# Shortening the hand-over from attention to the long convolution: last probability residual, second-to-last attention transpose copy, early outer products and the last skip product

A Trainium2 kernel in raw Bass, reviewed for correctness before it was run.

## The reference

~~~python
import numpy as np
import jax
import jax.numpy as jnp
def _softmax(x, axis=-1):
    return jax.nn.softmax(x, axis=axis)
def _gelu(x):
    return jax.nn.gelu(x, approximate=True)
def _silu(x):
    return jax.nn.silu(x)
def _sigmoid(x):
    return jax.nn.sigmoid(x)
def _layernorm(x, axis=-1, eps=1e-05):
    m = jnp.mean(x, axis=axis, keepdims=True)
    v = jnp.var(x, axis=axis, keepdims=True)
    return (x - m) / jnp.sqrt(v + eps)
def _scatter_add(tgt, idx, src, axis=0):
    return tgt.at[idx].add(src)
def _segment_sum(src, seg, n):
    return jax.ops.segment_sum(src, seg, n)
kernel_name = 'mk_decoder_preln_d1_seqx_r8_f0275c'
def setup_inputs(seed: int=0):
    np.random.seed(seed)
    _w = jnp.asarray
    def _rec_inputs():
        import jax
        import jax.numpy as jnp
        _rk = jax.random.key(seed)
        x = -0.0002928 + 1 * jax.random.normal(jax.random.fold_in(_rk, 1), (8, 128, 256), jnp.float32)
        _lenS = 128 - jax.random.randint(jax.random.fold_in(_rk, 7), (8,), 0, max(1, 128 // 4) + 1, jnp.int32)
        _lenS2 = 128 - jax.random.randint(jax.random.fold_in(_rk, 8), (8,), 0, max(1, 128 // 4) + 1, jnp.int32)
        fside_S2_0 = -0.00337071 + 1.01897 * jax.random.normal(jax.random.fold_in(_rk, 11), (128,), jnp.float32)
        _ctx_2048P = jax.random.normal(jax.random.fold_in(_rk, 12), (8, 16, 256), jnp.float32)
        _ctx_2048c = jax.random.dirichlet(jax.random.fold_in(_rk, 512), 0.3 * jnp.ones((16,), jnp.float32), (8, 128))
        _ctx_2048t = jnp.einsum('bsk,bkd->bsd', _ctx_2048c, _ctx_2048P)
        _ctx_2048t = _ctx_2048t * jax.lax.rsqrt(jnp.mean(jnp.square(_ctx_2048t)) + 1e-12) * 0.953939
        ctx_2048 = 0.000675642 + 1.00031 * (_ctx_2048t + 0.3 * jax.random.normal(jax.random.fold_in(_rk, 612), (8, 128, 256), jnp.float32))
        return (x, fside_S2_0, ctx_2048)
    x, fside_S2_0, ctx_2048 = _rec_inputs()
    def _L0_attn_setup():
        import jax, jax.numpy as jnp
        import numpy as np
        D_MODEL = 256
        N_HEADS = 16
        N_KV_HEADS = 4
        HEAD_DIM = D_MODEL // N_HEADS
        ROPE_BASE = 10000.0
        def _rope_tables(T, head_dim):
            half = head_dim // 2
            theta = 1.0 / ROPE_BASE ** (jnp.arange(half, dtype=jnp.float32) / half)
            m = jnp.arange(T, dtype=jnp.float32)
            freqs = jnp.outer(m, theta)
            return (jnp.cos(freqs), jnp.sin(freqs))
        def _apply_rope(x, cos, sin):
            half = x.shape[-1] // 2
            x1, x2 = (x[..., :half], x[..., half:])
            cos = cos[None, None, :, :]
            sin = sin[None, None, :, :]
            return jnp.concatenate([x1 * cos - x2 * sin, x1 * sin + x2 * cos], axis=-1)
        key = jax.random.key(seed)
        ks = jax.random.split(key, 5)
        B, T = (4, 256)
        x = jax.random.normal(ks[0], (B, T, D_MODEL), dtype=jnp.float32)
        Wq = jax.random.normal(ks[1], (D_MODEL, N_HEADS * HEAD_DIM), dtype=jnp.float32) * 0.02
        Wk = jax.random.normal(ks[2], (D_MODEL, N_KV_HEADS * HEAD_DIM), dtype=jnp.float32) * 0.02
        Wv = jax.random.normal(ks[3], (D_MODEL, N_KV_HEADS * HEAD_DIM), dtype=jnp.float32) * 0.02
        Wo = jax.random.normal(ks[4], (N_HEADS * HEAD_DIM, D_MODEL), dtype=jnp.float32) * (0.02 / np.sqrt(2.0))
        return {'x': x, 'Wq': Wq, 'Wk': Wk, 'Wv': Wv, 'Wo': Wo}
    _L0_attn_all = _L0_attn_setup()
    _L0_attn_in = {k: v for k, v in _L0_attn_all.items() if k in ('Wq', 'Wk', 'Wv', 'Wo')}
    del _L0_attn_all
    def _L0_xattn_setup():
        import jax, jax.numpy as jnp
        import numpy as np
        key = jax.random.key(seed)
        ks = jax.random.split(key, 5)
        B, D, L, NH = (2, 128, 256, 8)
        H = D // NH
        return {'v': jax.random.normal(ks[0], (B, D, L), jnp.float32), 'k': jax.random.normal(ks[1], (H, L), jnp.float32) * 0.1, 'bias': jax.random.normal(ks[2], (D,), jnp.float32), 'x1': jax.random.normal(ks[3], (B, D, L), jnp.float32), 'x2': jax.random.normal(ks[4], (B, D, L), jnp.float32), 'num_heads': NH}
    _L0_xattn_all = _L0_xattn_setup()
    _L0_xattn_in = {k: v for k, v in _L0_xattn_all.items() if k in ('k',)}
    del _L0_xattn_all
    def _L0_ffn_setup():
        import jax, jax.numpy as jnp
        import numpy as np
        D_MODEL = 256
        D_FF = 1024
        GSIZE = 64
        ACT_BITS = 8
        QB = 2 ** (ACT_BITS - 1) - 1
        EPS = 1e-05
        def _ste(x, q):
            return x + jax.lax.stop_gradient(q - x)
        def _quant_weight_1b(w):
            scale = jnp.mean(jnp.abs(w))
            return _ste(w, jnp.sign(w) * scale)
        def _quant_act(x):
            shp = x.shape
            xg = x.reshape(shp[:-1] + (shp[-1] // GSIZE, GSIZE))
            s = jnp.clip(jnp.max(jnp.abs(xg), axis=-1, keepdims=True), EPS, None)
            q = jnp.round(jnp.clip(xg * (QB / s), -QB, QB)) * (s / QB)
            return _ste(x, q.reshape(shp))
        def _bitlinear(x, w):
            return _quant_act(x) @ _quant_weight_1b(w).T
        key = jax.random.key(seed)
        kx, k1, k2, k3 = jax.random.split(key, 4)
        x = jax.random.normal(kx, (4, 256, D_MODEL), dtype=jnp.float32)
        w1 = jax.random.normal(k1, (D_FF, D_MODEL), dtype=jnp.float32) * 0.02
        w2 = jax.random.normal(k2, (D_FF, D_MODEL), dtype=jnp.float32) * 0.02
        w3 = jax.random.normal(k3, (D_MODEL, D_FF), dtype=jnp.float32) * 0.02
        return {'x': x, 'w1': w1, 'w2': w2, 'w3': w3}
    _L0_ffn_all = _L0_ffn_setup()
    _L0_ffn_in = {k: v for k, v in _L0_ffn_all.items() if k in ('w1', 'w2', 'w3')}
    del _L0_ffn_all
    return {'x': x, 'fside_S2_0': fside_S2_0, 'ctx_2048': ctx_2048, 'L0_attn_Wq': _L0_attn_in['Wq'], 'L0_attn_Wk': _L0_attn_in['Wk'], 'L0_attn_Wv': _L0_attn_in['Wv'], 'L0_attn_Wo': _L0_attn_in['Wo'], 'L0_xattn_k': _L0_xattn_in['k'], 'L0_ffn_w1': _L0_ffn_in['w1'], 'L0_ffn_w2': _L0_ffn_in['w2'], 'L0_ffn_w3': _L0_ffn_in['w3']}
def reference(x, fside_S2_0, ctx_2048, L0_attn_Wq, L0_attn_Wk, L0_attn_Wv, L0_attn_Wo, L0_xattn_k, L0_ffn_w1, L0_ffn_w2, L0_ffn_w3):
    import jax
    import jax.numpy as jnp
    def _L0_attn_ref(x, Wq, Wk, Wv, Wo):
        import jax, jax.numpy as jnp
        import numpy as np
        D_MODEL = 256
        N_HEADS = 16
        N_KV_HEADS = 4
        HEAD_DIM = D_MODEL // N_HEADS
        ROPE_BASE = 10000.0
        def _rope_tables(T, head_dim):
            half = head_dim // 2
            theta = 1.0 / ROPE_BASE ** (jnp.arange(half, dtype=jnp.float32) / half)
            m = jnp.arange(T, dtype=jnp.float32)
            freqs = jnp.outer(m, theta)
            return (jnp.cos(freqs), jnp.sin(freqs))
        def _apply_rope(x, cos, sin):
            half = x.shape[-1] // 2
            x1, x2 = (x[..., :half], x[..., half:])
            cos = cos[None, None, :, :]
            sin = sin[None, None, :, :]
            return jnp.concatenate([x1 * cos - x2 * sin, x1 * sin + x2 * cos], axis=-1)
        B, T, C = x.shape
        groups = N_HEADS // N_KV_HEADS
        q = (x @ Wq).reshape(B, T, N_HEADS, HEAD_DIM).transpose(0, 2, 1, 3)
        k = (x @ Wk).reshape(B, T, N_KV_HEADS, HEAD_DIM).transpose(0, 2, 1, 3)
        v = (x @ Wv).reshape(B, T, N_KV_HEADS, HEAD_DIM).transpose(0, 2, 1, 3)
        cos, sin = _rope_tables(T, HEAD_DIM)
        q = _apply_rope(q, cos, sin)
        k = _apply_rope(k, cos, sin)
        k = jnp.repeat(k, groups, axis=1)
        v = jnp.repeat(v, groups, axis=1)
        scale = 1.0 / np.sqrt(HEAD_DIM)
        scores = jnp.einsum('bhqd,bhkd->bhqk', q, k) * scale
        pos = jnp.arange(T)
        dist = jnp.minimum(pos[None, :] - pos[:, None], 0).astype(jnp.float32)
        slopes = 2.0 ** (-8.0 * jnp.arange(1, N_HEADS + 1, dtype=jnp.float32) / N_HEADS)
        alibi = slopes[:, None, None] * dist[None, :, :]
        scores = scores + alibi[None]
        causal = pos[None, :] > pos[:, None]
        scores = jnp.where(causal[None, None], -jnp.inf, scores)
        weights = jax.nn.softmax(scores, axis=-1)
        out = jnp.einsum('bhqk,bhkd->bhqd', weights, v)
        out = out.transpose(0, 2, 1, 3).reshape(B, T, N_HEADS * HEAD_DIM)
        return out @ Wo
    def _L0_xattn_ref(v, k, bias, x1, x2, num_heads):
        import jax, jax.numpy as jnp
        import numpy as np
        B, D, L = v.shape
        H = D // num_heads
        fft_size = 2 * L
        vr = v.reshape(B, H, num_heads, L)
        x1r = x1.reshape(B, H, num_heads, L)
        x2r = x2.reshape(B, H, num_heads, L)
        kv = vr[:, :, :, None, :] * x2r[:, :, None, :, :]
        k_f = jnp.fft.rfft(k.astype(jnp.float32), n=fft_size)
        y = jnp.fft.irfft(jnp.fft.rfft(kv, n=fft_size) * k_f[None, :, None, None, :], n=fft_size)[..., :L]
        skip = bias.astype(jnp.float32).reshape(H, num_heads)[None, :, :, None, None]
        y = y + kv * skip
        out = jnp.einsum('bhijl,bhil->bhjl', y, x1r)
        return out.reshape(B, D, L)
    def _L0_ffn_ref(x, w1, w2, w3):
        import jax, jax.numpy as jnp
        import numpy as np
        D_MODEL = 256
        D_FF = 1024
        GSIZE = 64
        ACT_BITS = 8
        QB = 2 ** (ACT_BITS - 1) - 1
        EPS = 1e-05
        def _ste(x, q):
            return x + jax.lax.stop_gradient(q - x)
        def _quant_weight_1b(w):
            scale = jnp.mean(jnp.abs(w))
            return _ste(w, jnp.sign(w) * scale)
        def _quant_act(x):
            shp = x.shape
            xg = x.reshape(shp[:-1] + (shp[-1] // GSIZE, GSIZE))
            s = jnp.clip(jnp.max(jnp.abs(xg), axis=-1, keepdims=True), EPS, None)
            q = jnp.round(jnp.clip(xg * (QB / s), -QB, QB)) * (s / QB)
            return _ste(x, q.reshape(shp))
        def _bitlinear(x, w):
            return _quant_act(x) @ _quant_weight_1b(w).T
        h = jax.nn.silu(_bitlinear(x, w1)) * _bitlinear(x, w2)
        return _bitlinear(h, w3)
    x = x + _L0_attn_ref(_layernorm(x, axis=-1), L0_attn_Wq, L0_attn_Wk, L0_attn_Wv, L0_attn_Wo)
    x = x + _L0_xattn_ref(_layernorm(x, axis=-1), L0_xattn_k, fside_S2_0, ctx_2048, ctx_2048, 8)
    x = x + _L0_ffn_ref(_layernorm(x, axis=-1), L0_ffn_w1, L0_ffn_w2, L0_ffn_w3)
    return x
_drawn_inputs = setup_inputs
def setup_inputs(seed=0):
    import zlib
    import numpy as np
    out = dict(_drawn_inputs(seed))
    spreads = {}
    factors = {'L0_attn_Wq': 8.0, 'L0_attn_Wk': 8.0, 'L0_ffn_w1': 8.0, 'L0_ffn_w2': 8.0, 'L0_ffn_w3': 8.0}
    for name, (base, spread) in spreads.items():
        noise = np.random.default_rng([zlib.crc32(name.encode()), seed]).standard_normal(out[name].shape)
        drawn = base * np.exp(spread * noise) if base else spread * noise
        out[name] = jnp.asarray(drawn.astype(out[name].dtype))
    for name, factor in factors.items():
        out[name] = (out[name] * factor).astype(out[name].dtype)
    return out
~~~

## The kernel before

This version passed the check below.

Parts that the change does not touch are left out, as marked.

~~~python
import concourse.bass as bass
import concourse.mybir as mybir
from contextlib import ExitStack
F32 = mybir.dt.float32
BF16 = mybir.dt.bfloat16
F16 = mybir.dt.float16
I8 = mybir.dt.int8
ALU = mybir.AluOpType
ACT = mybir.ActivationFunctionType
AX = mybir.AxisListType
P = 128
B = 8
C = 256
CK = C // P
NH, NKV, HD = 16, 4, 16
GRP = NH // NKV
QKW = (NH + NKV) * HD
QKVW = QKW + NKV * HD
PARTS = 6
AUG = 6
STK = PARTS * HD + AUG
VP = 3
VA = HD + 1
NV = 5
NRING = 4
G, NI = 16, 8
U = 4
FF = 1024
FK = FF // P
QG = 64
QB = 127.0
LN_EPS = 1e-5
Q_EPS = 1e-5
T_COS, T_SIN, T_ID, T_MASK, T_AUG, T_SEL = 0, QKW, 2 * QKW, 2 * QKW + P, 2 * QKW + 2 * P, 2 * QKW + 2 * P + (NH + NKV) * AUG
T_END = T_SEL + NH
# ... lines 36 to 38 left out
def decoder_layer(nc, x, ctx_t, skip, filt, wqkv, wo, w1t, w2t, w3t, table, out):
    with ExitStack() as stack:
        def sb(name, shape, dt=F32):
            return stack.enter_context(nc.sbuf_tensor(name, shape, dt))
        sems = {}
        def sem(name):
            if name not in sems:
                sems[name] = stack.enter_context(nc.semaphore(name))
# ... lines 47 to 75 left out
        nmT = sb("nmT", [P, 2, P], BF16)
        pT = sb("pT", [P, NH, P])
        pTh = sb("pTh", [P, 2, NH, P], F16)
        pTl = sb("pTl", [P, 2, NH, P], F16)
        osum = sb("osum", [P, 2, NH, VA])
        rl = sb("rl", [P, 2, NH])
# ... lines 82 to 87 left out
        vn = sb("vn", [P, 2, C])
        cT = sb("cT", [P, CK, B, P])
        skip_b = sb("skip_b", [P, P])
        skc = sb("skc", [P, CK, B, P])
        vT = sb("vT", [P, CK, B, P])
        wsk = sb("wsk", [P, CK, B, G])
        toep = sb("toep", [P, U, C])
        kv = sb("kv", [P, 2, CK, B, NI, NI])
        z = sb("z", [P, 2, CK, B, NI, NI])
        oT = sb("oT", [P, CK, B, P])
        w1f = sb("w1f", [P, CK, FF])
# ... lines 99 to 105 left out
        NX, NF = C // QG, FF // QG
# ... lines 107 to 121 left out
        xlo = sb("xlo", [P, 2, CK, P], F16)
        gate = pT[:, :, :].rearrange("p (u h) t -> p u (h t)", u=2)
        hid = pTh[:, :, :, :].rearrange("p u h t -> p (u h t)").bitcast(F32).rearrange("p (u f) -> p u f", u=2)
        hq = kv[:, :, :, :, :, :].rearrange("p u k b i j -> p u (k b i j)")
        ham = sb("ham", [P, 2, NF])
        hrc = sb("hrc", [P, 2, NF])
# ... lines 128 to 139 left out
        ring = stack.enter_context(nc.psum_tensor("ring", [P, NRING, 512], F32))
        pq = stack.enter_context(nc.psum_tensor("pq", [P, 2 * 512], BF16))
        pt = stack.enter_context(nc.psum_tensor("pt", [P, 512], F32))
        pproj = stack.enter_context(nc.psum_tensor("pproj", [P, 512], F32))
        pacc = stack.enter_context(nc.psum_tensor("pacc", [P, 512], F32))
# ... lines 145 to 148 left out
        def repeat(t):
            return t[:, :].rearrange("p (o k) -> p o k", o=1).broadcast_to([P, GRP, P])
        def conv_bank(b):
            return ring[:, b, :] if b < NRING else pt
        def over(t, n):
            return t.rearrange("p (g o) -> p g o", o=1).broadcast_to([P, t.shape[1], n])
        @block.sync
        def _(sp):
# ... lines 157 to 160 left out
            sp.dma_start(wo_s[:, :, :], wo.rearrange("(k p) n -> p k n", p=P)).then_inc(sem("wo_in"), 16)
            sp.dma_start(skip_b[:, :], skip.rearrange("(o d) -> o d", o=1).broadcast_to([P, P])).then_inc(sem("skip_in"), 16)
            sp.dma_start(cT[:, :, :, :].rearrange("p k b d -> p k (b d)"),
                         ctx_t.rearrange("(k p) n -> p k n", p=P)).then_inc(sem("ctx_in"), 16)
            for name, w, dst in (("w1_in", w1t, w1f), ("w2_in", w2t, w2f), ("w3_in", w3t, w3f)):
# ... lines 166 to 168 left out
            with sp.Fori(1, G // U) as n:
                for u in range(U):
                    sp.wait_ge(sem("conv_done"), n * (CK * U) + CK * (u + 1 - U))
                    src = filt[bass.ds(n * U + u, 1), :, :].rearrange("o p c -> (o p) c")
                    sp.dma_start(toep[:, u, :], src).then_inc(sem(f"toep_in{u}"), 16)
            for b in range(B):
# ... lines 175 to 179 left out
        def _(pe):
# ... lines 181 to 223 left out
            def scores(b, r):
                u = b % 2
                pe.wait_ge(sem(f"qT_ready{r}"), b + 1)
                pe.wait_ge(sem("kT_ready"), b + 1)
                if b == 0 and r == 0:
                    pe.wait_ge(sem("consts_ready"), 3)
                if b >= 1:
                    pe.wait_ge(sem("exp_done"), 2 * (b - 1) + r + 1)
                for j in range(2):
                    g = 2 * r + j
# ... lines 234 to 237 left out
                                  start=False, stop=(i == GRP - 1))
                last.then_inc(sem("scores_ps"), 1)
            def t_m(b):
                u = b % 2
                pe.wait_ge(sem("nm_ready"), 2 * (b + 1))
                pt_free(pe)
                tr(pt_bf[:, 0:P], nm_parts[:, u, :], ident_bf[:, :]).then_inc(sem("nmT_ps"), 1)
                pt_owner("nmT_ready", b + 1)
            def scores_t(b, r):
                u = b % 2
                if r == 0:
                    pe.wait_ge(sem("nmT_ready"), b + 1)
                pe.wait_ge(sem("max_done"), 2 * b + r + 1)
                for j in range(2):
                    g = 2 * r + j
                    bank = ring[:, g, :]
                    mm(bank, mask_bf[:, :], repeat(ident_bf), start=True, stop=False)
                    mm(bank, kT[0:STK, u, g, :], qT[0:STK, u, g * GRP:(g + 1) * GRP, :], start=False, stop=False)
                    for i in range(GRP):
                        last = mm(bank[:, i * P:(i + 1) * P], sel_bf[:, g * GRP + i, :], nmT[:, u, :],
                                  start=False, stop=(i == GRP - 1))
                last.then_inc(sem("scoresT_ps"), 1)
            def values(b, r):
                u = b % 2
                if r == 0:
                    pe.wait_ge(sem("vhi_ready"), b + 1)
                    pe.wait_ge(sem("vmid_ready"), b + 1)
                    pe.wait_ge(sem("vlow_ready"), b + 1)
                    if b >= 1:
                        pe.wait_ge(sem("x2_ready"), b)
                else:
                    pe.wait_ge(sem("raw_ready"), min(b + 5, B))
                pe.wait_ge(sem("pl_ready"), 2 * b + r + 1)
                bank = (pacc, pproj)[r]
                for i in range(8):
                    h = 8 * r + i
                    for part in (pTh, pTl):
                        last = mm(bank[:, i * VP * VA:(i + 1) * VP * VA], part[:, u, h, :],
                                  vaug[:, b % NV, h // GRP, :, :].rearrange("p c d -> p (c d)"),
                                  start=(part is pTh), stop=(part is pTl))
                last.then_inc(sem("values_ps"), 1)
            def t_a(b):
                u = b % 2
                pe.wait_ge(sem("at_ready"), b + 1)
                for k in range(CK):
                    last = tr(pacc[:, k * P:(k + 1) * P], at[:, u, k * P:(k + 1) * P], ident)
                last.then_inc(sem("atT_ps"), 1)
            def project(b):
                u = b % 2
                pe.wait_ge(sem("atT_ready"), b + 1)
                if b == 0:
                    pe.wait_ge(sem("wo_in"), 16)
                for k in range(CK):
                    last = mm(pacc[:, 0:C], atT[:, u, k, :], wo_s[:, k, :], start=(k == 0), stop=(k == CK - 1))
                last.then_inc(sem("proj_ps"), 1)
            def t_v(b):
                u = b % 2
                pe.wait_ge(sem("vn_ready"), b + 1)
                pt_free(pe)
                for k in range(CK):
                    last = tr(pt[:, k * P:(k + 1) * P], vn[:, u, k * P:(k + 1) * P], ident)
                last.then_inc(sem("vT_ps"), 1)
                pt_owner("vT_ready", b + 1)
            pe.wait_ge(sem("table_in"), 16)
            t_x(0)
# ... lines 303 to 340 left out
            t_v(B - 1)
            pe.wait_ge(sem("exp_done"), 2 * B)
            def conv(n, u, later):
                pe.wait_ge(sem(f"toep_in{u}"), n * 16 + 16)
                pe.wait_ge(sem("kv_ready"), n * (CK * U) + CK * (u + 1))
                if later:
                    pe.wait_ge(sem("z_ready"), n * (CK * U) + CK * (u - 1))
                kvu = kv[:, u % 2, :, :, :, :].rearrange("p k b i j -> p k (b i j)")
                mm(ring[:, 2 * (u % 2) + 1, :], toep[:, u, P:C], kvu[:, 0, :], start=True, stop=False)
                mm(ring[:, 2 * (u % 2) + 1, :], toep[:, u, 0:P], kvu[:, 1, :], start=False, stop=True)\
# ... lines 351 to 374 left out
            def t_xq(b):
                u = b % 2
                pe.wait_ge(sem("xq_ready"), b + 1)
                if b == 0:
                    pe.wait_ge(sem("vT_ready"), B)
                pt_free(pe)
                for k in range(CK):
# ... lines 382 to 391 left out
            def up(b, m):
                u = b % 2
                pe.wait_ge(sem("xlo_ready"), b + 1)
                if b == 0:
                    pe.wait_ge(sem("signs_ready"), 3)
                    pe.wait_ge(sem("x3_ready"), 2 * (m + 1))
                else:
                    pe.wait_ge(sem(("gate_ready", "hid_ready")[m]), b)
                w = (w1s, w2s)[m]
# ... lines 401 to 408 left out
            def t_h(b):
                u = b % 2
                pe.wait_ge(sem("hq_ready"), b + 1)
                if b >= 1:
                    pe.wait_ge(sem("hlo_ready"), 2 * b)
                else:
                    pe.wait_ge(sem("qT_ready1"), B)
                    pe.wait_ge(sem("raw_ready"), B)
# ... lines 417 to 462 left out
        def _(act):
# ... lines 464 to 478 left out
            def v_hi(b):
# ... lines 480 to 482 left out
                if b >= NV:
                    act.wait_ge(sem("values_ps"), 2 * (b - NV + 1))
                copy(vaug[:, b % NV, :, 0, 0:HD], split(raw[:, b % 2, QKW:QKVW], NKV)).then_inc(sem("vhi_ready"), 1)
            def v_mid(b):
                act.wait_ge(sem("vrest_ready"), b + 1)
                copy(vaug[:, b % NV, :, 1, 0:HD], vrest[:, b % 2, :, :]).then_inc(sem("vmid_ready"), 1)
            def hi_parts(b):
# ... lines 490 to 498 left out
                dst = qk[u][:, 0:NH, 0:3 * HD].rearrange("p h (s d) -> p h s d", s=3)
                copy(dst, q.rearrange("p h (o d) -> p h o d", o=1).broadcast_to([P, NH, 3, HD])).then_inc(sem("hi_ready"), 1)
                kd = qk[u][:, NH:NH + NKV, :]
                copy(kd[:, :, 0:HD], k).then_inc(sem("hi_ready"), 1)
                copy(kd[:, :, 3 * HD:4 * HD], k).then_inc(sem("k_hi_ready"), 1)
                copy(kd[:, :, 5 * HD:6 * HD], k).then_inc(sem("k_hi_ready"), 1)
            def mids(b):
# ... lines 506 to 509 left out
                dst = qk[u][:, 0:NH, 3 * HD:5 * HD].rearrange("p h (s d) -> p h s d", s=2)
                copy(dst, q.rearrange("p h (o d) -> p h o d", o=1).broadcast_to([P, NH, 2, HD]))\
                    .then_inc(sem("mid_ready"), 1)
                kd = qk[u][:, NH:NH + NKV, :]
# ... lines 514 to 527 left out
            def exps(b, r):
                u = b % 2
                act.wait_ge(sem("scoresT_ps"), 2 * b + r + 1)
                if b >= 2:
                    act.wait_ge(sem("values_ps"), 2 * (b - 2) + r + 1)
                src = ring[:, 2 * r:2 * r + 2, :].rearrange("p g t -> p (g t)")
                nc.scalar.activation(pTh[:, u, 8 * r:8 * r + 8, :].rearrange("p h t -> p (h t)"), src, ACT.Exp)\
                    .then_inc(sem("ph_ready"), 1)
                if b >= 1:
                    act.wait_ge(sem("pl_ready"), 2 * (b - 1) + r + 1)
                nc.scalar.activation(pT[:, 8 * r:8 * r + 8, :].rearrange("p h t -> p (h t)"), src, ACT.Exp)\
                    .then_inc(sem("exp_done"), 1)
            def e_a(b):
                u = b % 2
                act.wait_ge(sem("atT_ps"), b + 1)
# ... lines 543 to 545 left out
            def e_v(b):
                act.wait_ge(sem("vT_ps"), b + 1)
                copy(vT[:, :, b, :], pt[:, 0:C].rearrange("p (k t) -> p k t", k=CK)).then_inc(sem("vT_ready"), 1)
            e_x(0)
            e_qkv(0)
            v_hi(0)
            e_x(1)
            hi_parts(0)
            e_qkv(1)
            mids(0)
            v_hi(1)
            v_mid(0)
            e_x(2)
            e_k(0)
            hi_parts(1)
            mids(1)
            v_mid(1)
            e_qkv(2)
            e_m(0)
            v_hi(2)
            exps(0, 0)
            e_k(1)
            exps(0, 1)
            e_x(3)
            v_mid(2)
            hi_parts(2)
            e_qkv(3)
            v_hi(3)
            for s in range(1, B + 2):
                at_step(e_x, s + 3)
                at_step(mids, s + 1)
                at_step(hi_parts, s + 2)
                at_step(e_v, s - 3)
                at_step(e_m, s)
                at_step(e_qkv, s + 3)
                at_step(v_hi, s + 3)
                at_step(exps, s, 0)
                at_step(e_k, s + 1)
                at_step(exps, s, 1)
                at_step(e_a, s - 1)
                at_step(v_mid, s + 2)
            e_v(B - 1)
            for n, (name, src, dst) in enumerate((("w1_in", w1f, w1s), ("w2_in", w2f, w2s), ("w3_in", w3f, w3s))):
                act.wait_ge(sem(name), 16)
                if n:
                    act.wait_ge(sem("asum_ready"), n)
                flat = src[:, :, :].rearrange("p k n -> p (k n)")
                nc.scalar.activation(wabs[:, :], flat, ACT.Abs, accum_out=asum[:, n:n + 1]).then_inc(sem("asum_ready"), 1)
                nc.scalar.activation(dst[:, :, :].rearrange("p k n -> p (k n)"), flat, ACT.Sign).then_inc(sem("signs_ready"), 1)
            def e_xq(b):
                u = b % 2
                act.wait_ge(sem("xqT_ps"), b + 1)
                if b >= 2:
                    act.wait_ge(sem("up_ps"), b - 1)
                copy(xhi[:, u, :, :].rearrange("p k t -> p (k t)"), pt[:, 0:C]).then_inc(sem("xhi_ready"), 1)
            def silu(b):
                u = b % 2
                act.wait_ge(sem("gate_ps"), b + 1)
                if b == 0:
                    act.wait_ge(sem("sw_ready"), 1)
                if b >= 2:
                    act.wait_ge(sem("hid_ready"), b - 1)
                nc.scalar.activation(gate[:, u, :], ring[:, 0:2, :].rearrange("p g t -> p (g t)"), ACT.Silu,
                                     scale=sw[:, 0:1]).then_inc(sem("gate_ready"), 1)
            def round_h(b):
                u = b % 2
                act.wait_ge(sem("hscaled"), b + 1)
                if b >= 2:
                    act.wait_ge(sem("hq_ready"), b - 1)
                copy(hi8[:, u, :], hv[:, u, :]).then_inc(sem("hround_ready"), 1)
            def e_h(b, j):
                u = b % 2
# ... lines 618 to 654 left out
        def _(v):
            V = nc.vector
            tt, ts = V.tensor_tensor, V.tensor_scalar
            def wait(name, value):
                v.wait_ge(sem(name), value)
# ... lines 660 to 675 left out
            def norm1(b):
                u = b % 2
                wait("rs1_ready", min(b, 2) + 1)
                if b >= 2:
                    wait("xnT_ps", b - 1)
                ts(xn[:, u, :], xs[:, b, :], mv1[:, b, 0:1], rs1[:, b:b + 1], ALU.subtract, ALU.mult)\
                    .then_inc(sem("xn_ready"), 1)
            def rope(b):
# ... lines 684 to 686 left out
                if b >= 2:
                    wait("hi_ready", 2 * (b - 1))
                    wait("k_hi_ready", 2 * (b - 1))
                tt(rot[:, u, :], rot_a[:, :], rot_b[:, :], ALU.add).then_inc(sem("rot_ready"), 1)
            def rests(b):
                u = b % 2
                wait("hi_ready", 2 * (b + 1))
                tt(split(rest[:, u, :], NH + NKV), split(rot[:, u, :], NH + NKV), qk[u][:, :, 0:HD], ALU.subtract)\
                    .then_inc(sem("rest_ready"), 1)
            def lows(b):
                u = b % 2
                wait("mid_ready", 2 * (b + 1))
                r = split(rest[:, u, :], NH + NKV)
                tt(qk[u][:, 0:NH, 5 * HD:6 * HD], r[:, 0:NH, :], qk[u][:, 0:NH, 3 * HD:4 * HD], ALU.subtract)\
                    .then_inc(sem("low_ready"), 1)
                tt(qk[u][:, NH:NH + NKV, 2 * HD:3 * HD], r[:, NH:NH + NKV, :], qk[u][:, NH:NH + NKV, HD:2 * HD],
                   ALU.subtract).then_inc(sem("low_ready"), 1)
            def e_q(b, r):
                u = b % 2
                wait("qT_ps", 2 * b + r + 1)
                if b >= 2:
                    wait("scoresT_ps", 2 * (b - 1))
                V.tensor_copy(qT[0:STK, u, 8 * r:8 * r + 8, :].rearrange("p h t -> p (h t)"), pq[0:STK, :])\
                    .then_inc(sem(f"qT_ready{r}"), 1)
            def maxima(b, r):
                u = b % 2
                wait("scores_ps", 2 * b + r + 1)
                if b >= 2 and r == 0:
                    wait("nm_ready", 2 * (b - 1))
                V.tensor_reduce(nmax[:, u, 8 * r:8 * r + 8],
                                ring[:, 2 * r:2 * r + 2, :].rearrange("p g (i k) -> p (g i) k", i=GRP),
                                AX.X, ALU.max, negate=True).then_inc(sem("max_done"), 1)
                if r == 0:
                    return
                wait("max_done", 2 * (b + 1))
                if b >= 2:
                    wait("nmT_ps", b - 1)
                if b == 0:
                    wait("nm_zeroed", 1)
                V.tensor_copy(nm_parts[:, u, 0:NH], nmax[:, u, :]).then_inc(sem("nm_ready"), 1)
                wait("nm_ready", 2 * b + 1)
                tt(nm_parts[:, u, NH:2 * NH], nmax[:, u, :], nm_parts[:, u, 0:NH], ALU.subtract).then_inc(sem("nm_ready"), 1)
            def sum_values(b, r):
                u = b % 2
                wait("values_ps", 2 * b + r + 1)
                V.tensor_reduce(osum[:, u, 8 * r:8 * r + 8, :],
                                (pacc, pproj)[r][:, 0:8 * VP * VA].rearrange("p (h c d) -> p h d c", h=8, c=VP),
                                AX.X, ALU.add).then_inc(sem("osum_ready"), 1)
            def normalise(b):
                u = b % 2
                wait("osum_ready", 2 * (b + 1))
                V.reciprocal(rl[:, u, :], osum[:, u, :, HD]).then_inc(sem("rl_ready"), 1)
                wait("rl_ready", b + 1)
                if b >= 2:
                    wait("atT_ps", b - 1)
                tt(split(at[:, u, :], NH), osum[:, u, :, 0:HD], over(rl[:, u, :], HD), ALU.mult).then_inc(sem("at_ready"), 1)
            def residual2(b):
                u = b % 2
                wait("proj_ps", b + 1)
                tt(xs[:, b, :], pacc[:, 0:C], xs[:, b, :], ALU.add).then_inc(sem("x2_ready"), 1)
                wait("x2_ready", b + 1)
                V.bn_stats(st2[:, u, :], xs[:, b, :]).then_inc(sem("st2_ready"), 1)
                wait("st2_ready", b + 1)
                V.bn_aggr(mv2[:, u, :], st2[:, u, :]).then_inc(sem("mv2_ready"), 1)
                wait("mv2_ready", b + 1)
                ts(ve2[:, u:u + 1], mv2[:, u, 1:2], LN_EPS, None, ALU.add).then_inc(sem("ve2_ready"), 1)
            def norm2(b):
                u = b % 2
                wait("rs2_ready", b + 1)
                if b >= 2:
                    wait("vT_ps", b - 1)
                ts(vn[:, u, :], xs[:, b, :], mv2[:, u, 0:1], rs2[:, u:u + 1], ALU.subtract, ALU.mult)\
                    .then_inc(sem("vn_ready"), 1)
            stats1(0)
            wait("table_in", 16)
# ... lines 762 to 765 left out
            for u in range(2):
                V.tensor_copy(qk[u][:, :, PARTS * HD:STK], aug).then_inc(sem("aug_ready"), 1)
            norm1(1)
            V.tensor_copy(mask_bf[:, :], tab[:, T_MASK:T_MASK + P]).then_inc(sem("consts_ready"), 1)
            V.tensor_copy(sel_bf[:, :, :], over(tab[:, T_SEL:T_SEL + NH], P)).then_inc(sem("consts_ready"), 1)
            ts(neg_ident_bf[:, :], ident, -1.0, None, ALU.mult).then_inc(sem("neg_ready"), 1)
            stats1_rest()
            rope(0)
            norm1(2)
            rests(0)
            lows(0)
            e_q(0, 0)
            e_q(0, 1)
            rope(1)
            maxima(0, 0)
            rests(1)
            norm1(3)
            maxima(0, 1)
            lows(1)
            norm1(4)
            rope(2)
            e_q(1, 0)
            e_q(1, 1)
            maxima(1, 0)
            rests(2)
            norm1(5)
            maxima(1, 1)
            rope(3)
            for s in range(1, B + 2):
                if s > 1:
                    at_step(maxima, s, 1)
                at_step(residual2, s - 2)
                at_step(lows, s + 1)
                at_step(norm1, s + 5)
                at_step(sum_values, s - 1, 0)
                at_step(rests, s + 2)
                at_step(rope, s + 3)
                at_step(sum_values, s - 1, 1)
                at_step(normalise, s - 1)
                at_step(e_q, s + 1, 0)
                at_step(norm2, s - 2)
                at_step(e_q, s + 1, 1)
                at_step(maxima, s + 1, 0)
            wait("skv_ready", B)
            for k in range(CK):
                V.tensor_reduce(wsk[:, k, :, :].rearrange("p b g -> p (b g)"),
                                skc[:, k, :, :].rearrange("p b (g i) -> p (b g) i", i=NI), AX.X, ALU.add)\
                    .then_inc(sem("wsk_ready"), 1)
            def gate_and_sum(n, u, later):
                chans = bass.ds(n * (U * NI) + u * NI, NI)
                order = (1, 0)
                for i, k in enumerate(order):
                    wait("conv_done", n * (CK * U) + (CK * u + i + 1))
                    y = ring[:, 2 * (u % 2) + k, :].rearrange("p (b i j) -> p b i j", b=B, i=NI)
                    ci = cT[:, k, :, chans].rearrange("p b (i o) -> p b i o", o=1).broadcast_to([P, B, NI, NI])
                    tt(z[:, u % 2, k, :, :, :], y, ci, ALU.mult).then_inc(sem("z_ready"), 1)
                for i, k in enumerate(order):
                    wait("z_ready", n * (CK * U) + (CK * u + i + 1))
                    V.tensor_reduce(oT[:, k, :, chans], z[:, u % 2, k, :, :, :].rearrange("p b i j -> p b j i"),
                                    AX.X, ALU.add).then_inc(sem("oT_ready"), 1)
            for u in range(U):
                gate_and_sum(0, u, u >= 2)
            with v.Fori(1, G // U) as n:
                for u in range(U):
                    gate_and_sum(n, u, True)
            wait("sw_ps", 1)
            V.tensor_copy(sw[:, :], pacc[:, 0:3]).then_inc(sem("sw_ready"), 1)
            def residual3(b):
                u = b % 2
                wait("conv_ps", b + 1)
                tt(xs[:, b, :], conv_bank(b)[:, 0:C], xs[:, b, :], ALU.add).then_inc(sem("x3_ready"), 1)
                wait("x3_ready", b + 1)
                V.bn_stats(st3[:, u, :], xs[:, b, :]).then_inc(sem("st3_ready"), 1)
# ... lines 839 to 842 left out
            def scales_x(b):
# ... lines 844 to 848 left out
                wait("x_rc", b + 1)
                tt(split(xv[:, u, :], NX), split(x3n[:, u, :], NX), over(xrc[:, u, :], QG), ALU.mult)\
                    .then_inc(sem("xscaled"), 1)
            def scales(am, rc, sc, src, groups, name, b):
# ... lines 853 to 855 left out
                wait(name + "_amax", b + 1)
                ts(sc[:, u, :], am[:, u, :], Q_EPS, 1.0 / QB, ALU.max, ALU.mult).then_inc(sem(name + "_sc"), 1)
                wait(name + "_sc", b + 1)
                V.reciprocal(rc[:, u, :], sc[:, u, :]).then_inc(sem(name + "_rc"), 1)
            def hidden(b):
# ... lines 861 to 865 left out
                V.scalar_tensor_tensor(hid[:, u, :], ring[:, 2:4, :].rearrange("p g t -> p (g t)"), sw[:, 1:2],
                                       gate[:, u, :], ALU.mult, ALU.mult).then_inc(sem("hid_ready"), 1)
                wait("hid_ready", b + 1)
                scales(ham, hrc, hsc, hid, NF, "h", b)
# ... lines 870 to 872 left out
            def dequant_x(b):
# ... lines 874 to 877 left out
                V.scalar_tensor_tensor(split(xq[:, u, :], NX), split(xv[:, u, :], NX), -QB, over(xsc[:, u, :], QG),
                                       ALU.max, ALU.mult).then_inc(sem("xq_ready"), 1)
            def dequant_h(b):
                u = b % 2
# ... lines 882 to 885 left out
                V.scalar_tensor_tensor(split(hq[:, u, :], NF), split(hi8[:, u, :], NF), -QB, over(hrel[:, u, :], QG),
                                       ALU.max, ALU.mult).then_inc(sem("hq_ready"), 1)
            def result(b):
                u = b % 2
                wait("down_ps", b + 1)
                wait("hout_ready", b + 1)
                if b >= 2:
                    wait(f"out_stored{u}", 16 * (b // 2))
                V.scalar_tensor_tensor(res[:, u, :], pacc[:, 0:C], hout[:, b:b + 1], xs[:, b, :], ALU.mult, ALU.add)\
                    .then_inc(sem("out_ready"), 1)
            wait("sw_ready", 1)
# ... lines 897 to 914 left out
        def _(gp):
            Q = nc.gpsimd
# ... lines 917 to 925 left out
            def rsqrt1(b):
                gp.wait_ge(sem("ve1_ready"), b + 1)
                which = slice(b, b + 1) if b < 2 else slice(2, B)
                Q.tensor_tensor(rs1[:, which], ve1[:, which], half_neg[:, which], ALU.pow).then_inc(sem("rs1_ready"), 1)
            def v_rest(b):
# ... lines 931 to 933 left out
                Q.tensor_tensor(vrest[:, b % 2, :, :], split(raw[:, b % 2, QKW:QKVW], NKV), vaug[:, b % NV, :, 0, 0:HD],
                                ALU.subtract).then_inc(sem("vrest_ready"), 1)
            def v_low(b):
                gp.wait_ge(sem("vmid_ready"), b + 1)
                Q.tensor_tensor(vaug[:, b % NV, :, 2, 0:HD], vrest[:, b % 2, :, :], vaug[:, b % NV, :, 1, 0:HD],
                                ALU.subtract).then_inc(sem("vlow_ready"), 1)
            def p_low(b, r):
                u = b % 2
                gp.wait_ge(sem("exp_done"), 2 * b + r + 1)
                if b >= 2:
                    gp.wait_ge(sem("values_ps"), 2 * (b - 2) + r + 1)
                heads = slice(8 * r, 8 * r + 8)
                Q.tensor_tensor(pTl[:, u, heads, :], pT[:, heads, :], pTh[:, u, heads, :], ALU.subtract)\
                    .then_inc(sem("pl_ready"), 1)
            def terms(b):
                u = b % 2
# ... lines 950 to 952 left out
                if b >= 1:
                    gp.wait_ge(sem("rot_ready"), b)
                Q.tensor_tensor(rot_a[:, :], raw[:, u, 0:QKW], tab[:, T_COS:T_COS + QKW], ALU.mult)\
                    .then_inc(sem("cos_terms"), 1)
                rv = raw[:, u, 0:QKW].rearrange("p (h s d) -> p h s d", s=2, d=HD // 2)
                tv = tab[:, T_SIN:T_SIN + QKW].rearrange("p (h s d) -> p h s d", s=2, d=HD // 2)
                ov = rot_b[:, :].rearrange("p (h s d) -> p h s d", s=2, d=HD // 2)
                for s in range(2):
                    Q.tensor_tensor(ov[:, :, s, :], rv[:, :, 1 - s, :], tv[:, :, s, :], ALU.mult)\
                        .then_inc(sem("sin_terms"), 1)
            def skip_sum(b):
                if b == 0:
                    gp.wait_ge(sem("ctx_in"), 16)
                    gp.wait_ge(sem("skip_in"), 16)
                Q.tensor_tensor(skc[:, :, b, :], cT[:, :, b, :],
                                skip_b[:, :].rearrange("p (o d) -> p o d", o=1).broadcast_to([P, CK, P]),
                                ALU.mult).then_inc(sem("skc_ready"), 1)
                gp.wait_ge(sem("vT_ready"), b + 1)
                gp.wait_ge(sem("skc_ready"), b + 1)
                Q.tensor_tensor(skc[:, :, b, :], skc[:, :, b, :], vT[:, :, b, :], ALU.mult).then_inc(sem("skv_ready"), 1)
            def rsqrt2(b):
                u = b % 2
                gp.wait_ge(sem("ve2_ready"), b + 1)
                if b >= 2:
                    gp.wait_ge(sem("vn_ready"), b - 1)
                Q.tensor_tensor(rs2[:, u:u + 1], ve2[:, u:u + 1], half_neg[:, 0:1], ALU.pow).then_inc(sem("rs2_ready"), 1)
            rsqrt1(0)
            rsqrt1(1)
            terms(0)
            v_rest(0)
            rsqrt1(2)
            terms(1)
            v_rest(1)
            v_low(0)
            v_low(1)
            terms(2)
            v_rest(2)
            p_low(0, 0)
            p_low(0, 1)
            terms(3)
            v_rest(3)
            for s in range(1, B + 4):
                at_step(v_low, s + 1)
                at_step(terms, s + 3)
                at_step(v_rest, s + 3)
                at_step(skip_sum, s - 3)
                at_step(rsqrt2, s - 2)
                at_step(p_low, s, 0)
                at_step(p_low, s, 1)
            def outer(n, u, later):
                ch = bass.ds(n * (U * NI) + u * NI, NI)
                if later:
                    gp.wait_ge(sem("conv_done"), n * (CK * U) + CK * (u - 1))
                for k in range(CK):
                    vi = vT[:, k, :, ch].rearrange("p b (i o) -> p b i o", o=1).broadcast_to([P, B, NI, NI])
                    cj = cT[:, k, :, ch].rearrange("p b (o j) -> p b o j", o=1).broadcast_to([P, B, NI, NI])
                    Q.tensor_tensor(kv[:, u % 2, k, :, :, :], vi, cj, ALU.mult).then_inc(sem("kv_ready"), 1)
                if not later and u == 0:
                    gp.wait_ge(sem("wsk_ready"), CK)
                for k in range(CK):
                    Q.tensor_tensor(skc[:, k, :, ch], cT[:, k, :, ch],
                                    wsk[:, k, :, bass.ds(n * U + u, 1)].broadcast_to([P, B, NI]), ALU.mult)\
                        .then_inc(sem("skip_ready"), 1)
            for u in range(U):
                outer(0, u, u >= 2)
            with gp.Fori(1, G // U) as n:
                for u in range(U):
                    outer(n, u, True)
            gp.wait_ge(sem("eps_ready"), 2)
            def rsqrt3(b):
                u = b % 2
                gp.wait_ge(sem("mv3_ready"), b + 1)
                if b >= 2:
                    gp.wait_ge(sem("x3n_ready"), b - 1)
                Q.tensor_tensor(ve3[:, u:u + 1], mv3[:, u, 1:2], ln_eps[:, :], ALU.add).then_inc(sem("ve3_ready"), 1)
                Q.tensor_tensor(nmean[:, u:u + 1], zero[:, :], mv3[:, u, 0:1], ALU.subtract).then_inc(sem("nmean_ready"), 1)
                gp.wait_ge(sem("ve3_ready"), b + 1)
                Q.tensor_tensor(rs3[:, u:u + 1], ve3[:, u:u + 1], half_neg[:, 0:1], ALU.pow).then_inc(sem("rs3_ready"), 1)
                gp.wait_ge(sem("rs3_ready"), b + 1)
                gp.wait_ge(sem("nmean_ready"), b + 1)
                Q.tensor_tensor(nb3[:, u:u + 1], nmean[:, u:u + 1], rs3[:, u:u + 1], ALU.mult).then_inc(sem("nb3_ready"), 1)
            def scale_h(b):
                u = b % 2
                gp.wait_ge(sem("h_rc"), b + 1)
                if b >= 2:
                    gp.wait_ge(sem("hround_ready"), b - 1)
                Q.tensor_tensor(split(hv[:, u, :], NF), split(hid[:, u, :], NF), over(hrc[:, u, :], QG), ALU.mult)\
                    .then_inc(sem("hscaled"), 1)
            def relative_h(b):
                u = b % 2
                gp.wait_ge(sem("hinv_ready"), b + 1)
                gp.wait_ge(sem("htop_ready"), b + 1)
                if b >= 2:
                    gp.wait_ge(sem("hq_ready"), b - 1)
                Q.tensor_tensor(hrel[:, u, :], hsc[:, u, :], hinv[:, u:u + 1].broadcast_to([P, NF]), ALU.mult)\
                    .then_inc(sem("hrel_ready"), 1)
                Q.tensor_tensor(hout[:, b:b + 1], htop[:, u:u + 1], sw[:, 2:3], ALU.mult).then_inc(sem("hout_ready"), 1)
            rsqrt3(0)
            rsqrt3(1)
# ... lines 1052 to 1056 left out
def _tables(np):
# ... lines 1058 to 1062 left out
    for h in range(NH + NKV):
        f = np.float32(HD ** -0.5 if h < NH else 1.0)
        c = T_COS + h * HD
        t[:, c:c + half], t[:, c + half:c + HD] = cos * f, cos * f
# ... lines 1067 to 1092 left out
def kernel(x, fside_S2_0, ctx_2048, L0_attn_Wq, L0_attn_Wk, L0_attn_Wv, L0_attn_Wo, L0_xattn_k,
# ... lines 1094 to 1111 left out
    aps = {n: nc.dram_tensor(n, a.shape, F32, kind="ExternalInput").ap() for n, a in arrays.items()}
    out = nc.dram_tensor("out", (B, P, C), F32, kind="ExternalOutput").ap()
# ... lines 1114 to 1117 left out
~~~

## The change

The change shortens the stretch between the last sequence's attention and the first convolution matmuls. The last fp16 probability residual moves from GpSimd to the Vector engine under its own semaphore, and the Scalar engine copies the second-to-last attention transpose before the last pair of exponentials. GpSimd starts the first two channel groups' outer products on seven of the eight sequences and adds the eighth once its `vT` arrives. The last skip product moves behind those products, so the convolution can start sooner.

~~~diff
--- before.py
+++ after.py
@@ -266,9 +266,12 @@
                     if b >= 1:
                         pe.wait_ge(sem("x2_ready"), b)
                 else:
                     pe.wait_ge(sem("raw_ready"), min(b + 5, B))
-                pe.wait_ge(sem("pl_ready"), 2 * b + r + 1)
+                if b == B - 1 and r == 1:
+                    pe.wait_ge(sem("last_pl_ready"), 1)
+                else:
+                    pe.wait_ge(sem("pl_ready"), 2 * b + r + 1)
                 bank = (pacc, pproj)[r]
                 for i in range(8):
                     h = 8 * r + i
                     for part in (pTh, pTl):
@@ -580,10 +583,13 @@
                 at_step(e_qkv, s + 3)
                 at_step(v_hi, s + 3)
                 at_step(exps, s, 0)
                 at_step(e_k, s + 1)
+                if s == B - 1:
+                    e_a(s - 1)
                 at_step(exps, s, 1)
-                at_step(e_a, s - 1)
+                if s != B - 1:
+                    at_step(e_a, s - 1)
                 at_step(v_mid, s + 2)
             e_v(B - 1)
             for n, (name, src, dst) in enumerate((("w1_in", w1f, w1s), ("w2_in", w2f, w2s), ("w3_in", w3f, w3s))):
                 act.wait_ge(sem(name), 16)
@@ -725,8 +731,13 @@
                     wait("nm_zeroed", 1)
                 V.tensor_copy(nm_parts[:, u, 0:NH], nmax[:, u, :]).then_inc(sem("nm_ready"), 1)
                 wait("nm_ready", 2 * b + 1)
                 tt(nm_parts[:, u, NH:2 * NH], nmax[:, u, :], nm_parts[:, u, 0:NH], ALU.subtract).then_inc(sem("nm_ready"), 1)
+            def last_p_low():
+                wait("exp_done", 2 * B)
+                wait("values_ps", 2 * (B - 3) + 2)
+                tt(pTl[:, (B - 1) % 2, 8:NH, :], pT[:, 8:NH, :], pTh[:, (B - 1) % 2, 8:NH, :], ALU.subtract)\
+                    .then_inc(sem("last_pl_ready"), 1)
             def sum_values(b, r):
                 u = b % 2
                 wait("values_ps", 2 * b + r + 1)
                 V.tensor_reduce(osum[:, u, 8 * r:8 * r + 8, :],
@@ -794,8 +805,10 @@
             for s in range(1, B + 2):
                 if s > 1:
                     at_step(maxima, s, 1)
                 at_step(residual2, s - 2)
+                if s == B:
+                    last_p_low()
                 at_step(lows, s + 1)
                 at_step(norm1, s + 5)
                 at_step(sum_values, s - 1, 0)
                 at_step(rests, s + 2)
@@ -990,30 +1003,44 @@
             p_low(0, 0)
             p_low(0, 1)
             terms(3)
             v_rest(3)
-            for s in range(1, B + 4):
+            for s in range(1, B + 3):
                 at_step(v_low, s + 1)
                 at_step(terms, s + 3)
                 at_step(v_rest, s + 3)
                 at_step(skip_sum, s - 3)
                 at_step(rsqrt2, s - 2)
                 at_step(p_low, s, 0)
-                at_step(p_low, s, 1)
+                if s < B - 1:
+                    at_step(p_low, s, 1)
+            def products(n, u, k, seqs, name):
+                ch = bass.ds(n * (U * NI) + u * NI, NI)
+                shape = [P, seqs.stop - seqs.start, NI, NI]
+                vi = vT[:, k, seqs, ch].rearrange("p b (i o) -> p b i o", o=1).broadcast_to(shape)
+                cj = cT[:, k, seqs, ch].rearrange("p b (o j) -> p b o j", o=1).broadcast_to(shape)
+                Q.tensor_tensor(kv[:, u % 2, k, seqs, :, :], vi, cj, ALU.mult).then_inc(sem(name), 1)
             def outer(n, u, later):
-                ch = bass.ds(n * (U * NI) + u * NI, NI)
                 if later:
                     gp.wait_ge(sem("conv_done"), n * (CK * U) + CK * (u - 1))
-                for k in range(CK):
-                    vi = vT[:, k, :, ch].rearrange("p b (i o) -> p b i o", o=1).broadcast_to([P, B, NI, NI])
-                    cj = cT[:, k, :, ch].rearrange("p b (o j) -> p b o j", o=1).broadcast_to([P, B, NI, NI])
-                    Q.tensor_tensor(kv[:, u % 2, k, :, :, :], vi, cj, ALU.mult).then_inc(sem("kv_ready"), 1)
-                if not later and u == 0:
-                    gp.wait_ge(sem("wsk_ready"), CK)
+                    for k in range(CK):
+                        products(n, u, k, slice(0, B), "kv_ready")
+                skip_share(n, u)
+            def skip_share(n, u):
+                ch = bass.ds(n * (U * NI) + u * NI, NI)
                 for k in range(CK):
                     Q.tensor_tensor(skc[:, k, :, ch], cT[:, k, :, ch],
                                     wsk[:, k, :, bass.ds(n * U + u, 1)].broadcast_to([P, B, NI]), ALU.mult)\
                         .then_inc(sem("skip_ready"), 1)
+            for u in range(2):
+                for k in range(CK):
+                    products(0, u, k, slice(0, B - 1), "kv_begun")
+            gp.wait_ge(sem("vT_ready"), B)
+            for u in range(2):
+                for k in range(CK):
+                    products(0, u, k, slice(B - 1, B), "kv_ready")
+            skip_sum(B - 1)
+            gp.wait_ge(sem("wsk_ready"), CK)
             for u in range(U):
                 outer(0, u, u >= 2)
             with gp.Fori(1, G // U) as n:
                 for u in range(U):
~~~

## The check

The check is the build for the chip, then a run in the instruction-level simulator with its race detector on. The run must end, and the outputs must be finite and agree with the reference within bounds. The ways it can end:

A. it passes
B. a data race: two accesses to the same memory (SBUF, PSUM or DRAM) that nothing orders, a PSUM bank conflict among them
C. a semaphore race: a wait that different increments can meet, or an increment or clear that is not ordered with a wait and can change what the wait sees
D. deadlock or hang: instructions wait on each other for ever, whether the build finds the cycle, the simulator stops, or the run times out
E. NaN or inf turns up in an output or on the way
F. wrong values: finite, but they differ from the reference by more than the check allows
G. a read of memory that was never written or still holds another tile's data, or an access out of bounds
H. the build refuses the kernel: no space, an operand or instruction that the hardware rules do not allow, or a check of the builder such as low-precision accumulation
I. the chip stops the program with an error

## The review, before the run

**Last residual on the Vector engine.** `last_p_low` waits for `exp_done` 16, so `pT` and `pTh` of (7,1) are written. It also waits for `values_ps` 12, so `values(5,1)`, the last reader of that `pTl` half, is done. `pl_ready` now ends at 15. The largest visible waits on it are 15 in `values(7,0)` and 14 in `exps(7,1)`. `values(7,1)` takes `last_pl_ready`. A leftover wait for 16 in unseen lines would hang, but none is visible. Safe.

**Order on the Vector engine.** `residual2(6)` comes before `last_p_low`. It needs `project(6)`, not `exps(7,1)`. `maxima(7,1)` ran one step earlier, so `scores_t(7,1)` and `exps(7,1)` can proceed. No cycle.

**`e_a(6)` ahead of `exps(7,1)`.** It needs `t_a(6)`. `values(7,0)` waits for `x2_ready` 7, so `t_a(6)` and `project(6)` must precede it on the tensor engine. There is no `scores(8)` that needs `exp_done` in between. Safe.

**`kv` counts.** The four last-sequence products raise `kv_ready` to 2 and then 4, which is what `conv(0,0)` and `conv(0,1)` ask for. Groups 2 and 3 and the groups of the `Fori` trips add two each under `if later`, after `conv_done`. Nothing waits on `kv_begun`, so `conv` relies on GpSimd instructions completing in order. The kernel already relies on this for the Scalar engine: `p_low` waits for `exp_done` to read `pTh`. Slices and broadcast shapes agree.

**GpSimd loop bound against the explicit `skip_sum(B - 1)`.** This place deserves the least trust. `at_step` must admit 0 to B-1 and drop the rest. For example, `sum_values` is offered index 8 at s = 9, which could never be satisfied.

The old `range(1, B + 4)` ran s = 1..11. `at_step(skip_sum, s - 3)` reached 7 at s = 10, and s = 11 did nothing. The new `range(1, B + 3)` runs s = 1..10. It removes only the empty trip, so `skip_sum(7)` still runs in the loop. The added `skip_sum(B - 1)` runs it a second time. Dropping it from the loop would need `range(1, B + 2)`.

The first run raises `skc_ready` and `skv_ready` to 8. That releases `wait("skv_ready", B)` on the Vector engine, whose two `tensor_reduce` instructions read all of `skc`, sequence 7 included.

GpSimd meanwhile issues the eight partial products and re-enters `skip_sum(7)`. With b = 7 nothing is waited for before the write `Q.tensor_tensor(skc[:, :, b, :], cT[:, :, b, :], ...)`. The only wait since the first run is `vT_ready` 8, which says nothing about the Vector engine. The wait for `wsk_ready` comes after the second run. So the `wsk` reads and the rewrite of `skc[:, :, 7, :]` are unordered. A reduce that lands between the two writes would sum `cT * skip` without `vT`.

Inside the second run, `gp.wait_ge(sem("skc_ready"), b + 1)` asks for 8, which the first run already supplied. The in-place multiply is therefore not held behind the rewrite it reads, whose increment is the ninth. The rewrite itself is not held behind the first run's in-place multiply either. The Trainium skill's "GPSIMD Engine Reference" says an instruction's completion holds back only whatever waits on its semaphore, not the next Pool instruction.

**Numerics.** Both runs compute the same product, so with lucky timing the values could agree. The missing order remains for the race detector. No new NaN source, PSUM bank or dtype appears.

Chances: A 5%, B 85%, C 3%, D 3%, E 0.5%, F 1.5%, G 0.5%, H 1%, I 0.5%.

Forecast: B

## The result

The version failed with a data race.

~~~text
RaceCondition: Single-core race (core 0)
WRITE(skc) without proper synchronization with prior op WRITE(skc) which is Pool instruction #94, but this WRITE is only synchronized with Pool instructions through #93.
Prior Instruction I-3441 :  PL TensorTensor wait:S[skc_ready]>=8 out=[dt.float32@skc_set+896:[[2048, 128], [1024, 2], [1, 128]]] in=[dt.float32@skc_set+896:[[2048, 128], [1024, 2], [1, 128]], dt.float32@vT_set+896:[[2048, 128], [1024, 2], [1, 128]]] op=AluOpType.mult  update:S[skv_ready]++1
Current Instruction I-3451 :  PL TensorTensor out=[dt.float32@skc_set+896:[[2048, 128], [1024, 2], [1, 128]]] in=[dt.float32@cT_set+896:[[2048, 128], [1024, 2], [1, 128]], dt.float32@skip_b_set:[[128, 128], [0, 2], [1, 128]]] op=AluOpType.mult  update:S[skc_ready]++1
~~~

## The repair

A later version passed the same check. Against the failing version:

~~~diff
--- before.py
+++ after.py
@@ -998,19 +998,19 @@
             v_rest(1)
             v_low(0)
             v_low(1)
             terms(2)
             v_rest(2)
             p_low(0, 0)
             p_low(0, 1)
             terms(3)
             v_rest(3)
-            for s in range(1, B + 3):
+            for s in range(1, B + 2):
                 at_step(v_low, s + 1)
                 at_step(terms, s + 3)
                 at_step(v_rest, s + 3)
                 at_step(skip_sum, s - 3)
                 at_step(rsqrt2, s - 2)
                 at_step(p_low, s, 0)
                 if s < B - 1:
                     at_step(p_low, s, 1)
             def products(n, u, k, seqs, name):
~~~

## Why

**The fault.** The new text places a product outside the loop:

`skip_sum(B - 1)`

It is meant to replace the loop's last skip product, but the loop still issues that product. Its bound changed from `range(1, B + 4)` to `range(1, B + 3)`. With B = 8 the new range runs s = 1..10. `at_step(skip_sum, s - 3)` reaches index 7 at s = 10, so only the empty trip s = 11 was removed. Sequence 7 is therefore processed twice.

**How the message arises.** A row of `skc` has 2 × 8 × 128 = 2048 elements. Offset 896 is 7 × 128, so both accesses in the message touch `skc[:, :, 7, :]`.

The prior instruction is the in-place multiply by `vT`. Its wait is `S[skc_ready]>=8` and its update is `S[skv_ready]++1`, which fits only b = 7. The current instruction writes `cT * skip_b` to the same place and raises `skc_ready`. It follows that multiply, so it is the first half of a second run. The multiply is the second half of the run inside the loop.

Between the two, GpSimd issues the eight partial products. Its only wait there is `gp.wait_ge(sem("vT_ready"), B)`, which counts Scalar engine copies. `skip_sum` itself waits before its first write only `if b == 0`. So nothing on GpSimd has waited for the `skv_ready` increment of the earlier multiply. The tool says the same: that multiply is Pool instruction #94, and the rewrite is synchronised only through #93. A likely reading is that #93 is the first run's own rewrite, for which #94 waited. The message does not say so.

Two further hazards follow from the same double run, and no run above reports them. The first run brings `skv_ready` to 8 and releases `wait("skv_ready", B)`, so the Vector engine may read `skc` during the rewrite. The second run's `gp.wait_ge(sem("skc_ready"), b + 1)` is already met by the first run's eighth increment.

**The repair.** It changes one line, to `range(1, B + 2)`. The loop now ends at s = 9, where `skip_sum` reaches 6. `rsqrt2` still reaches 7 at s = 9, and the other steps have ended by then, so nothing else is lost. `skip_sum(7)` runs once, after the products. `skc_ready` and `skv_ready` each end at 8, so both waits again mean what they say. This cures the race, because the second write no longer exists.

The remaining parts of the change are untouched in the passing version: `last_p_low`, `last_pl_ready`, the moved `e_a`, and `kv_begun` with no waiter. They have nothing to do with this failure.

**Not settled.** The detector reported one pair, so the evidence does not show whether the Vector engine's reads would also have been reported. It also does not show whether the output values would have been wrong.

## On a chip

Harm is possible but depends on timing: the Trainium skill's "Trainium Architecture — The Big Picture" calls unsynchronised access by independent engines a real hazard, and by the code the Vector engine's sum over `skc` could read sequence 7 between the second run's two writes, without its `vT` factor. For the reported Pool pair, the "GPSIMD Engine Reference" has each core keep to its own 16 partitions and start an instruction once its share of the one before is finished, and both instructions are elementwise on the same partitions, so that pair alone looks less dangerous. Nothing shown ran on a chip.

## The review in hindsight

The forecast was right, and the deciding step was the trip count: "The new `range(1, B + 3)` runs s = 1..10. It removes only the empty trip, so `skip_sum(7)` still runs in the loop." The review also named the bound that the repair later used, `range(1, B + 2)`.

Its emphasis differed from the report. It worked out the Vector engine's reads of `skc` first and at most length. The pair that the tool named, the first run's in-place multiply against the second run's rewrite, got one sentence near the end, followed by a skill page cited for it: "The rewrite itself is not held behind the first run's in-place multiply either." Both come from the same double run.

The meaning of `at_step` was inferred from the out-of-range index offered to `sum_values`. The message bears out that the loop admits index 7, since it shows a multiply waiting for `skc_ready` 8 followed by another rewrite at offset 896.

## What to carry to other kernels

When a call is moved out of a loop whose steps are offset and guarded by range, work out the last index that the loop still issues, with numbers, for the old bound and the new one. When a step is issued twice with the same index, the first run's increments already meet the cumulative waits on the step's own counters, so those waits do not order the second run. Two writes to the same bytes on the same GpSimd queue were reported as a race here, so check that the second waits for the first to complete, directly or through another engine's semaphore.
